# A change to a kernel

A Trainium2 kernel in raw Bass. Each change is traced through the code before it is run; then its result is given, and at the end why.

## The inputs

The reference program's inputs, by name, type and shape:

~~~text
L0_attn_x: float32 [4, 1024, 256]
L0_attn_Wq: float32 [256, 256]
L0_attn_Wk: float32 [256, 64]
L0_attn_Wv: float32 [256, 64]
L0_attn_Wo: float32 [256, 256]
L0_ffn_router_weight: float32 [16, 256]
L0_ffn_router_bias: float32 [16]
L0_ffn_w_gate: float32 [16, 128, 256]
L0_ffn_w_up: float32 [16, 128, 256]
L0_ffn_w_down: float32 [16, 256, 128]
~~~

## The kernel

This version passes the check below. Parts that the changes do not touch are left out, as marked.

~~~python
from contextlib import ExitStack
import concourse.bass as bass
from concourse import mybir
F32 = mybir.dt.float32
F32R = mybir.dt.float32r
BF16 = mybir.dt.bfloat16
ALU = mybir.AluOpType
ACT = mybir.ActivationFunctionType
AX_X = mybir.AxisListType.X
P = 128
BANK = 512
LN_EPS = 1e-5
ROUTED_SCALE = 2.5
NEG_INF = -1.0e9
Q_PARTS = (0, 0, 1, 1, 0, 2)
K_PARTS = (0, 1, 0, 1, 2, 0)
def build_layer(nc, x, wq, wk, wv, wo, wr, bias, wg, wu, wd, out):
    NB, SEQ, D = x.shape
    T = NB * SEQ
    NT = T // P
    KC = D // P
    KV = wk.shape[1]
    HD = 16
    NH = D // HD
    NG = KV // HD
    REP = NH // NG
    E, _, I = wg.shape
    EG, PG = 4, E // 4
    NBLK = T // BANK
    TB = BANK // P
    SCALE = float(HD) ** -0.5
    NPART = len(Q_PARTS)
    KROWS = NPART * HD
    NGRP = NB * NG
    KT = SEQ // P
# ... lines 36 to 61 stand in the diff
        ident = sb("ident", [P, P], F32)
        ident_bf = sb("ident_bf", [P, P], BF16)
        bias_sb = sb("bias_sb", [P, E], F32)
# ... lines 65 to 70 stand in the diff
        wa_lo = sb("wa_lo", [P, KC, WA], F32R, sa)
        wo_sb = sb("wo_sb", [P, KC, D], F32, sa)
        xn = sb("xn", [P, TB, D], F32, sa)
        stats = sb("stats", [P, NT, 6], F32, sa)
        mv = sb("mv", [P, NT, 2], F32, sa)
        var_eps = sb("var_eps", [P, NT], F32, sa)
        std = sb("std", [P, NT], F32, sa)
# ... lines 78 to 84 stand in the diff
        num_sb = sb("num_sb", [P, 2, KC, BANK], F32, sc)
        den_sb = sb("den_sb", [P, 2, KC, BANK], F32, sc)
# ... lines 87 to 117 stand in the diff
        h = [sb(f"h{p}", [P, BANK], F32, se) for p in range(2)]
        h_hi = [sb(f"h_hi{p}", [P, BANK], F32R, se) for p in range(2)]
        h_lo = [sb(f"h_lo{p}", [P, BANK], F32R, se) for p in range(2)]
# ... lines 121 to 124 left out
        consts = sem("consts")
        wa_hi_done, wa_lo_done = sem("wa_hi_done"), sem("wa_lo_done")
        ln_step = sem("ln_step")
        ve_done, std_done, xn_done = sem("ve_done"), sem("std_done"), sem("xn_done")
# ... lines 129 to 137 stand in the diff
        st_done, exp_done, pv_done = sem("st_done"), sem("exp_done"), sem("pv_done")
        o_done, o_stored = sem("o_done"), sem("o_stored")
        scores_done, route = sem("scores_done"), sem("route")
        attn_loaded = [sem("attn_loaded0"), sem("attn_loaded1")]
        rden_done, attn_done, ahi_done, alo_done = sem("rden_done"), sem("attn_done"), sem("ahi_done"), sem("alo_done")
        y_done, acc_done = sem("y_done"), sem("acc_done")
        we_loaded = [sem("we_loaded0"), sem("we_loaded1")]
        whi_done, wlo_done = sem("whi_done"), sem("wlo_done")
        g_done, u_done, silu_done = sem("g_done"), sem("u_done"), sem("silu_done")
        h_done, hhi_done, hlo_done = sem("h_done"), sem("hhi_done"), sem("hlo_done")
# ... lines 148 to 161 stand in the diff
                last = pe.matmul(psum, l, r, start=(i == 0), stop=(i == len(terms) - 1))
            return last
        block = ctx.enter_context(nc.Block())
        @block.sync
        def _(sp):
            for c in range(NBLK):
                sp.dma_start(X[:, TB * c:TB * (c + 1), :], x_t[:, TB * c:TB * (c + 1), :]).then_inc(x_loaded[c], 16)
# ... lines 169 to 231 stand in the diff
                             wg[bass.ds(e, 1), :, :].rearrange("e (k p) i -> p (e k) i", p=P)).then_inc(we_loaded[p], 16)
                sp.dma_start(w[:, KC * I:2 * KC * I].rearrange("p (k i) -> p k i", k=KC),
                             wu[bass.ds(e, 1), :, :].rearrange("e (k p) i -> p (e k) i", p=P)).then_inc(we_loaded[p], 16)
                sp.dma_start(w[:, 2 * KC * I:WE],
                             wd[bass.ds(e, 1), :, :].rearrange("e i d -> i (e d)")).then_inc(we_loaded[p], 16)
            load_attn(0)
# ... lines 238 to 261 stand in the diff
                               pattern=[[1, EG], [-1, EG]], channel_multiplier=0).then_inc(consts, 1)
            for n in range(NBLK):
# ... lines 264 to 285 stand in the diff
                if n >= 1:
                    pool.wait_ge(ahi_done, n)
# ... lines 288 to 290 left out
        def _(act):
# ... lines 292 to 304 left out
            for c in range(NBLK):
                if c + 1 < NBLK:
                    root(c + 1)
# ... lines 308 to 326 stand in the diff
            act.activation(scores[:, :, :], logits[:, :, :], ACT.Sigmoid).then_inc(scores_done, 1)
            def exps(n):
                for s in range(STEPS):
                    for r in range(REP):
                        u = REP * s + r
                        if r == 0:
                            act.wait_ge(pv_done, STEPS * n + s - 1 + PV0)
                        act.wait_ge(st_done, UNITS * n + u + 1)
# ... lines 335 to 344 stand in the diff
                act.activation(w_hi[p][:, :], w_raw[p][:, :], ACT.Copy).then_inc(whi_done, 1)
            def silu(k, par, first=False):
                act.wait_ge(g_done, k + 1)
                if not first:
                    act.wait_ge(h_done, k - 1)
                act.activation(act_g[par][:, :], banks[par][:, :], ACT.Silu).then_inc(silu_done, 1)
# ... lines 351 to 380 stand in the diff
                step[0] += 1
                dve.wait_ge(s, step[0])
            def ln_stats(c):
# ... lines 384 to 386 left out
                for t in tiles:
                    last = dve.bn_stats(stats[:, t, :], X[:, t, :])
# ... lines 389 to 393 left out
            def ln_apply(c):
# ... lines 395 to 402 left out
                for i in range(TB):
                    t = TB * c + i
                    if c >= 1:
                        dve.wait_ge(tp_done, 2 * (c - 1) + i // 2 + 1)
# ... lines 407 to 413 stand in the diff
            dve.wait_ge(wa_hi_done, 2)
# ... lines 415 to 467 stand in the diff
            c_lo, c_hi = choice[:, :, :, 0:PG:2], choice[:, :, :, 1:PG:2]
            pair_max = work1[:, :, 0:2 * EG].rearrange("p t (g e) -> p t g e", g=EG)
# ... lines 470 to 472 left out
            first, second, third = small[:, 0, :, :], small[:, 1, :, :], small[:, 2, :, :]
# ... lines 474 to 517 left out
            r_(dve.tensor_reduce(cnt[:, 0, :], above, AX_X, ALU.add))
            r_(dve.tensor_scalar(cnt[:, 0, :], cnt[:, 0, :], 1e-20, None, ALU.add))
# ... lines 520 to 542 stand in the diff
            def gated(k, par, first=False):
                dve.wait_ge(u_done, k + 1)
                dve.wait_ge(silu_done, k + 1)
                if not first:
                    dve.wait_ge(hhi_done, k - 1)
                    dve.wait_ge(hlo_done, k - 1)
                dve.tensor_tensor(h[par][:, :], banks[2 + par][:, :], act_g[par][:, :], ALU.mult).then_inc(h_done, 1)
# ... lines 550 to 565 stand in the diff
                        final = last and p == 1
# ... lines 567 to 577 stand in the diff
                for q in range(2 * c, 2 * c + 2):
                    if q >= 2:
                        pe.wait_ge(lo_done, q - 1)
                    for t in range(2):
                        pe.wait_ge(xn_done, 2 * q + t + 1)
                        for k in range(KC):
                            at = 2 * P * k + P * t
# ... lines 585 to 588 left out
            def project(c):
                sl = slice(BANK * c, BANK * (c + 1))
                pe.wait_ge(lo_done, 2 * c + 2)
                if c == 0:
                    pe.wait_ge(wa_lo_done, 2)
                for j in range(3):
                    if c >= 1:
                        pe.wait_ge(rest_done, 3 * (c - 1) + j + 1)
                    M = P if j < 2 else KV
                    lhs = [(wa_hi[:, k, P * j:P * j + M], wa_lo[:, k, P * j:P * j + M]) for k in range(KC)]
                    three(pe, banks[2 + j][0:M, :], lhs, [xT(k, sl) for k in range(KC)]).then_inc(qk_done, 1)
                if c >= 2:
                    pe.wait_ge(vr_read, 2 * (c - 1))
                for t in range(TB):
                    at = BANK * c + P * t
# ... lines 604 to 680 stand in the diff
                sl = slice(BANK * blk, BANK * (blk + 1))
                rhs = [xT(c, sl) for c in range(KC)]
                for m, (read, done) in enumerate(((silu_done, g_done), (h_done, u_done))):
                    if not first:
                        pe.wait_ge(read, k - 1)
                    at = KC * I * m
                    lhs = [(w_hi[p][:, at + I * c:at + I * (c + 1)], w_lo[p][:, at + I * c:at + I * (c + 1)]) for c in range(KC)]
# ... lines 688 to 705 stand in the diff
                        final = last and p == 1
                        if not (final and j == NBLK - 1):
                            if j == NBLK - 1:
# ... lines 709 to 719 stand in the diff
    import concourse.bacc as bacc
    from concourse.bass_utils import run_bass_kernel_spmd
# ... lines 722 to 734 left out
~~~

## The check

Each version is built for the chip and then run in the instruction-level simulator with its race detector on. The run must end, and the outputs must be finite and agree with the reference within bounds. A version can fail by a data race, a semaphore race, a deadlock, NaN or inf, wrong values, a read of memory that it has not written, or a refusal by the build. The simulator fills memory that was never written with NaN and refuses most reads of bytes that still belong to an earlier tile.

## Change 1, to the kernel above

~~~diff
--- before.py
+++ after.py
@@ -36,26 +36,29 @@
     QB = SEQ // BANK
     STEPS = QB * KT
     UNITS = STEPS * REP
-    MX_FIRST, MX_PER = 3, 6
+    PAIRS = REP * KT
+    MX_STEPS = 13
+    RING = 3
     WA = D + 2 * KV + E
     VR = KV + E
     WE = KC * I * 2 + D
     x_t = x.rearrange("b s d -> (b s) d").rearrange("(t p) d -> p t d", p=P)
     out_t = out.rearrange("b s d -> (b s) d").rearrange("(t p) d -> p t d", p=P)
-    q_parts = nc.dram_tensor("q_parts", [3, D, T], BF16, kind="Internal").ap()
-    k_parts = nc.dram_tensor("k_parts", [3, KV, T], BF16, kind="Internal").ap()
-    attn_num = nc.dram_tensor("attn_num", [D, T], F32, kind="Internal").ap()
-    attn_sum = nc.dram_tensor("attn_sum", [D, T], F32, kind="Internal").ap()
+    q_parts = nc.dram_tensor("q_parts", [3, NB * D, SEQ], BF16, kind="Internal").ap()
+    k_parts = nc.dram_tensor("k_parts", [3, NB * KV, SEQ], BF16, kind="Internal").ap()
+    attn_num = nc.dram_tensor("attn_num", [NB * D, SEQ], F32, kind="Internal").ap()
+    attn_sum = nc.dram_tensor("attn_sum", [NB * D, SEQ], F32, kind="Internal").ap()
     with ExitStack() as ctx:
         def sb(name, shape, dt, scope=ctx):
             return scope.enter_context(nc.sbuf_tensor(name, shape, dt))
         def sem(name):
             return ctx.enter_context(nc.semaphore(name))
-        banks = [ctx.enter_context(nc.psum_tensor(f"bank{i}", [P, BANK], F32)) for i in range(8)]
+        psum = ctx.enter_context(nc.psum_tensor("psum", [P, 8 * BANK], F32))
+        banks = [psum[:, BANK * i:BANK * (i + 1)] for i in range(8)]
         X = sb("X", [P, NT, D], F32)
         xT_hi = sb("xT_hi", [P, KC, T], F32R)
         xT_lo = sb("xT_lo", [P, KC, T], F32R)
-        V_all = sb("V_all", [P, NT, NG, 2 * HD], F32)
+        V_all = sb("V_all", [P, NGRP, KT, HD], F32)
         logits = sb("logits", [P, NT, E], F32)
         scores = sb("scores", [P, NT, E], F32)
         combine = sb("combine", [P, NT, E], F32)
@@ -65,6 +68,8 @@
         earlier = sb("earlier", [P, EG, EG], F32)
         wo_hi = sb("wo_hi", [P, KC, D], F32R)
         wo_lo = sb("wo_lo", [P, KC, D], F32R)
+        w_raw = [sb(f"w_raw{p}", [P, WE], F32) for p in range(2)]
+        cnt = sb("cnt", [P, 3, NT], F32)
         sa = ExitStack()
         wa = sb("wa", [P, KC, WA], F32, sa)
         wa_hi = sb("wa_hi", [P, KC, WA], F32R, sa)
@@ -78,7 +83,7 @@
         rstd0 = sb("rstd0", [P, NT], F32, sa)
         newton = sb("newton", [P, NT], F32, sa)
         rstd = sb("rstd", [P, NT], F32, sa)
-        part = [[sb(f"part{i}_{j}", [P, 2, BANK], BF16, sa) for j in range(3)] for i in range(3)]
+        part = [[sb(f"part{i}_{j}", [P, BANK], BF16, sa) for j in range(3)] for i in range(3)]
         rest = [sb(f"rest_{j}", [P, BANK], F32, sa) for j in range(3)]
         sa.close()
         sc = ExitStack()
@@ -87,31 +92,33 @@
         attn = sb("attn", [P, KC, BANK], F32, sc)
         attn_hi = sb("attn_hi", [P, KC, BANK], F32R, sc)
         attn_lo = sb("attn_lo", [P, KC, BANK], F32R, sc)
-        choice = sb("choice", [P, NT, EG, PG], F32, sc)
-        work1 = sb("work1", [P, NT, E], F32, sc)
-        work2 = sb("work2", [P, NT, E], F32, sc)
-        work3 = sb("work3", [P, NT, E], F32, sc)
-        top8 = sb("top8", [P, NT, 8], F32, sc)
-        gsc = sb("gsc", [P, NT, EG], F32, sc)
-        small = sb("small", [P, 4, NT, EG], F32, sc)
-        cnt = sb("cnt", [P, 3, NT], F32, sc)
         sc.close()
         sa2 = ExitStack()
-        hold = sb("hold", [P, 10700], F32, sa2)
+        hold = sb("hold", [P, 8200], F32, sa2)
         bb = ExitStack()
-        QS = [sb(f"QS{p}", [P, REP, SEQ], BF16, bb) for p in range(2)]
-        KS = [sb(f"KS{p}", [P, SEQ], BF16, bb) for p in range(2)]
-        V = [sb(f"V{p}", [P, KT, 2 * HD], F32, bb) for p in range(2)]
+        QS = [sb("QS0", [P, REP, SEQ], BF16, bb)]
+        KS = [sb(f"KS{p}", [P, SEQ], BF16, bb) for p in range(RING)]
+        V = [sb(f"V{p}", [P, KT, 2 * HD], F32, bb) for p in range(RING)]
         probs = [sb(f"probs{p}", [P, REP, BANK], F32, bb) for p in range(2)]
+        qmax = sb("qmax", [P, PAIRS], F32, bb)
+        mrest = sb("mrest", [P, PAIRS], F32, bb)
+        mparts = sb("mparts", [P, 3, PAIRS], BF16, bb)
+        mrows = sb("mrows", [3 * PAIRS, P], BF16, bb)
         O_sb = sb("O_sb", [P, QB, BANK], F32, bb)
-        umax = sb("umax", [P, UNITS], F32, bb)
-        qmax = sb("qmax", [P, UNITS // 2], F32, bb)
-        mrest = sb("mrest", [P, UNITS // 2], F32, bb)
-        mparts = sb("mparts", [P, 3, UNITS // 2], BF16, bb)
-        mrows = sb("mrows", [3 * UNITS // 2, P], BF16, bb)
+        b2 = ExitStack()
+        QS += [sb(f"QS{p}", [P, REP, SEQ], BF16, b2) for p in range(1, RING)]
+        b2.close()
+        rt = ExitStack()
+        choice = sb("choice", [P, NT, EG, PG], F32, rt)
+        work1 = sb("work1", [P, NT, E], F32, rt)
+        work2 = sb("work2", [P, NT, E], F32, rt)
+        work3 = sb("work3", [P, NT, E], F32, rt)
+        top8 = sb("top8", [P, NT, 8], F32, rt)
+        gsc = sb("gsc", [P, NT, EG], F32, rt)
+        small = sb("small", [P, 4, NT, EG], F32, rt)
+        rt.close()
         bb.close()
         se = ExitStack()
-        w_raw = [sb(f"w_raw{p}", [P, WE], F32, se) for p in range(2)]
         w_hi = [sb(f"w_hi{p}", [P, WE], F32R, se) for p in range(2)]
         w_lo = [sb(f"w_lo{p}", [P, WE], F32R, se) for p in range(2)]
         act_g = [sb(f"act_g{p}", [P, BANK], F32, se) for p in range(2)]
@@ -129,9 +136,10 @@
         tp_done, hi_done, lo_done = sem("tp_done"), sem("hi_done"), sem("lo_done")
         qk_done, vr_done, vr_read = sem("qk_done"), sem("vr_done"), sem("vr_read")
         p1_done, rest_done, p2_done, p3_done = sem("p1_done"), sem("rest_done"), sem("p2_done"), sem("p3_done")
-        parts_stored = [sem("parts_stored0"), sem("parts_stored1")]
-        stacks_loaded, negmax_loaded = sem("stacks_loaded"), sem("negmax_loaded")
-        v_loaded = [sem("v_loaded0"), sem("v_loaded1")]
+        parts_stored = sem("parts_stored")
+        stacks_loaded = [sem(f"stacks_loaded{p}") for p in range(RING)]
+        v_loaded = [sem(f"v_loaded{p}") for p in range(RING)]
+        negmax_loaded = sem("negmax_loaded")
         mx_done, mx_read = sem("mx_done"), sem("mx_read")
         chain = sem("chain")
         mparts_done, mT_done, mrows_done = sem("mparts_done"), sem("mT_done"), sem("mrows_done")
@@ -148,14 +156,16 @@
         stored = sem("stored")
         EXP0 = UNITS
         PV0 = 2
-        O0 = 2
+        O0 = 1
         def ring_before(u):
             if u >= 3:
                 return u - 2
             return max(v for v in range(UNITS) if v % 3 == u) + 1 - UNITS
-        def mx_units(step):
-            lo = (step - MX_FIRST) * MX_PER
-            return range(max(lo, 0), min(max(lo + MX_PER, 0), UNITS)) if step >= MX_FIRST else range(0)
+        def mx_pairs(step):
+            s0, s1 = min(step, MX_STEPS), min(step + 1, MX_STEPS)
+            return range(PAIRS * s0 // MX_STEPS, PAIRS * s1 // MX_STEPS)
+        def turn(k):
+            return k + (k + 1) // 2 if isinstance(k, int) and k < 2 * NBLK else k + NBLK
         def three(pe, psum, lhs, rhs):
             terms = [(l, r) for (lh, ll), (rh, rl) in zip(lhs, rhs) for l, r in ((lh, rh), (lh, rl), (ll, rh))]
             for i, (l, r) in enumerate(terms):
@@ -169,63 +179,53 @@
             for n in range(NBLK):
                 for j in range(3):
                     M = P if j < 2 else KV
-                    dst = q_parts[:, P * j:P * (j + 1), :] if j < 2 else k_parts
+                    dst, row = (q_parts, D * (n // 2) + P * j) if j < 2 else (k_parts, KV * (n // 2))
                     for i in range(3):
                         sp.wait_ge((p1_done, p2_done, p3_done)[i], 3 * n + j + 1)
-                        sp.dma_start(dst[i, :, BANK * n:BANK * (n + 1)],
-                                     part[i][j][0:M, n % 2, :]).then_inc(parts_stored[n % 2], 16)
-            def load_stacks(b, g, p):
-                q0, t0 = g * (REP * HD), b * SEQ
+                        sp.dma_start(dst[i, row:row + M, BANK * (n % 2):BANK * (n % 2 + 1)],
+                                     part[i][j][0:M, :]).then_inc(parts_stored, 16)
+            def load_stacks(m, p):
                 for s, (i, j) in enumerate(zip(Q_PARTS, K_PARTS)):
                     sp.dma_start(QS[p][HD * s:HD * (s + 1), :, :],
-                                 q_parts[i, bass.ds(q0, REP * HD), bass.ds(t0, SEQ)].rearrange("(h d) t -> d h t", d=HD)
-                                 ).then_inc(stacks_loaded, 16)
+                                 q_parts[i, bass.ds(m * (REP * HD), REP * HD), :].rearrange("(h d) t -> d h t", d=HD)
+                                 ).then_inc(stacks_loaded[p], 16)
                     sp.dma_start(KS[p][HD * s:HD * (s + 1), :],
-                                 k_parts[j, bass.ds(g * HD, HD), bass.ds(t0, SEQ)]).then_inc(stacks_loaded, 16)
-            def load_v(b, g, p):
-                sp.dma_start(V[p][:, :, :], V_all[:, bass.ds(b * KT, KT), bass.ds(g, 1), :].rearrange("p t g d -> p t (g d)")
+                                 k_parts[j, bass.ds(m * HD, HD), :]).then_inc(stacks_loaded[p], 16)
+            def load_v(m, p):
+                sp.dma_start(V[p][:, :, 0:HD], V_all[:, bass.ds(m, 1), :, :].rearrange("p m t d -> p (m t) d")
                              ).then_inc(v_loaded[p], 16)
-            def negmax(n, p):
-                sp.wait_ge(mrows_done, n + 1)
+            def negmax(m, p):
+                sp.wait_ge(mrows_done, m + 1)
                 sp.dma_start(QS[p][KROWS:KROWS + 3, :, :].rearrange("a h (t q) -> a (h t) q", q=P),
                              mrows[:, :]).then_inc(negmax_loaded, 16)
-            for p in range(2):
-                sp.wait_ge(parts_stored[p], 16 * 9 * NBLK // 2)
+            def next_loads(n, p):
+                sp.wait_ge(st_done, UNITS * n + UNITS)
+                sp.wait_ge(parts_stored, 16 * 9 * NBLK)
+                load_stacks(n + RING, p)
+                sp.wait_ge(pv_done, STEPS * n + STEPS + PV0)
+                sp.wait_ge(vr_read, 2 * NBLK)
+                load_v(n + RING, p)
+            sp.wait_ge(parts_stored, 16 * 9 * NBLK)
             sp.wait_ge(vr_read, 2 * NBLK)
-            sp.wait_ge(consts, 4)
-            load_stacks(0, 0, 0)
-            load_v(0, 0, 0)
-            sp.wait_ge(stacks_loaded, 16 * 2 * NPART)
-            load_stacks(0, 1, 1)
-            load_v(0, 1, 1)
+            for p in range(RING):
+                load_stacks(p, p)
+                load_v(p, p)
             negmax(0, 0)
-            def group_io(b, half, p, nb=None, nhalf=None, more_max=True):
-                n = b * NG + half * 2 + p
-                if more_max:
-                    negmax(n + 1, 1 - p)
-                if nb is not None:
-                    sp.wait_ge(st_done, UNITS * n + UNITS)
-                    for par in range(2):
-                        sp.wait_ge(parts_stored[par], 16 * 9 * NBLK // 2)
-                    load_stacks(nb, nhalf * 2 + p, p)
-                    sp.wait_ge(pv_done, STEPS * n + STEPS + PV0)
-                    sp.wait_ge(vr_read, 2 * NBLK)
-                    load_v(nb, nhalf * 2 + p, p)
-            with sp.Fori(0, NB - 1) as b:
-                for half in range(2):
-                    for p in range(2):
-                        group_io(b, half, p, b + half, 1 - half)
-            b = NB - 1
-            for p in range(2):
-                group_io(b, 0, p, b, 1)
-            group_io(b, 1, 0)
-            group_io(b, 1, 1, more_max=False)
-            sp.wait_ge(o_stored, 16 * 2 * REP * NGRP)
-            num_v = attn_num.rearrange("(k p) t -> p k t", p=P)
-            den_v = attn_sum.rearrange("(k p) t -> p k t", p=P)
+            with sp.Fori(0, NGRP // RING - 1) as i:
+                for p in range(RING):
+                    negmax(RING * i + p + 1, (p + 1) % RING)
+                    next_loads(RING * i + p, p)
+            for n in range(NGRP - 1 - RING, NGRP - 1):
+                negmax(n + 1, (n + 1) % RING)
+                if n + RING < NGRP:
+                    next_loads(n, n % RING)
+            num_v = attn_num.rearrange("(b k p) t -> b p k t", p=P, k=KC)
+            den_v = attn_sum.rearrange("(b k p) t -> b p k t", p=P, k=KC)
             def load_attn(n):
-                sp.dma_start(num_sb[:, n % 2, :, :], num_v[:, :, BANK * n:BANK * (n + 1)]).then_inc(attn_loaded[n % 2], 16)
-                sp.dma_start(den_sb[:, n % 2, :, :], den_v[:, :, BANK * n:BANK * (n + 1)]).then_inc(attn_loaded[n % 2], 16)
+                b, cols = n // 2, slice(BANK * (n % 2), BANK * (n % 2 + 1))
+                sp.wait_ge(o_stored, 16 * 2 * REP * NG * (b + 1))
+                sp.dma_start(num_sb[:, n % 2, :, :], num_v[b, :, :, cols]).then_inc(attn_loaded[n % 2], 16)
+                sp.dma_start(den_sb[:, n % 2, :, :], den_v[b, :, :, cols]).then_inc(attn_loaded[n % 2], 16)
             def load_expert(e, p):
                 w = w_raw[p]
                 sp.dma_start(w[:, 0:KC * I].rearrange("p (k i) -> p k i", k=KC),
@@ -238,24 +238,29 @@
             load_attn(1)
             load_expert(0, 0)
             load_expert(1, 1)
+            def refill(e, p):
+                sp.wait_ge(whi_done, e - 1)
+                sp.wait_ge(wlo_done, e - 1)
+                load_expert(e, p)
             for n in range(2, NBLK):
                 sp.wait_ge(attn_done, n - 1)
                 load_attn(n)
-            with sp.Fori(0, E // 2 - 1) as i:
+                if n <= 3:
+                    refill(n, n - 2)
+            with sp.Fori(2, E // 2) as i:
                 for p in range(2):
-                    sp.wait_ge(whi_done, 2 * i + p + 1)
-                    sp.wait_ge(wlo_done, 2 * i + p + 1)
-                    load_expert(2 * i + 2 + p, p)
+                    refill(2 * i + p, p)
             for n in range(NBLK):
-                sp.wait_ge(acc_done, NT + TB * ((E - 1) * NBLK + n + 1))
+                sp.wait_ge(acc_done, TB * (turn((E - 1) * NBLK + n) + 1))
                 sp.dma_start(out_t[:, TB * n:TB * (n + 1), :], X[:, TB * n:TB * (n + 1), :]).then_inc(stored, 16)
             sp.wait_ge(stored, 16 * NBLK)
         @block.gpsimd
         def _(pool):
             pool.memset(ident[:, :], 0.0).then_inc(consts, 1)
             pool.memset(earlier[:, :, :], 1.0).then_inc(consts, 1)
-            pool.memset(V_all[:, :, :, HD:2 * HD], 1.0).then_inc(consts, 1)
-            pool.wait_ge(consts, 3)
+            for p in range(RING):
+                pool.memset(V[p][:, :, HD:2 * HD], 1.0).then_inc(v_loaded[p], 16)
+            pool.wait_ge(consts, 2)
             pool.affine_select(out=ident[:, :], in_=ident[:, :], compare_op=ALU.not_equal, fill=1.0, base=0,
                                pattern=[[-1, P]], channel_multiplier=1).then_inc(consts, 1)
             pool.affine_select(out=earlier[:, :, :], in_=earlier[:, :, :], compare_op=ALU.is_gt, fill=0.0, base=0,
@@ -264,22 +269,18 @@
                 for j in range(3):
                     M = P if j < 2 else KV
                     u = 3 * n + j
-                    if n >= 2:
-                        pool.wait_ge(parts_stored[n % 2], 16 * 9 * (n // 2))
+                    if n >= 1:
+                        pool.wait_ge(parts_stored, 16 * 9 * n)
                     pool.wait_ge(p2_done, u + 1)
                     pool.wait_ge(rest_done, u + 1)
-                    pool.tensor_tensor(part[2][j][0:M, n % 2, :], rest[j][0:M, :], part[1][j][0:M, n % 2, :],
+                    pool.tensor_tensor(part[2][j][0:M, :], rest[j][0:M, :], part[1][j][0:M, :],
                                        ALU.subtract).then_inc(p3_done, 1)
-            def store(n, b, g):
+            with pool.Fori(0, NGRP) as n:
                 pool.wait_ge(o_done, 2 * n + 2 + O0)
                 for r in range(REP):
-                    rows = bass.ds(g * (REP * HD) + r * HD, HD)
                     for dst, at in ((attn_num, 2 * HD * r), (attn_sum, 2 * HD * r + HD)):
-                        pool.dma_start(dst[rows, bass.ds(b * SEQ, SEQ)],
-                                     O_sb[at:at + HD, :, :]).then_inc(o_stored, 16)
-            with pool.Fori(0, NB) as b:
-                for g in range(NG):
-                    store(b * NG + g, b, g)
+                        pool.dma_start(dst[bass.ds(n * (REP * HD) + r * HD, HD), :],
+                                       O_sb[at:at + HD, :, :]).then_inc(o_stored, 16)
             for n in range(NBLK):
                 pool.wait_ge(attn_loaded[n % 2], 32 * (n // 2 + 1))
                 pool.wait_ge(rden_done, n + 1)
@@ -308,19 +309,19 @@
                 for q in range(2 * c, 2 * c + 2):
                     act.wait_ge(tp_done, q + 1)
                     act.activation(xT_hi[:, :, 2 * P * q:2 * P * (q + 1)],
-                                   banks[q % 2][:, :].rearrange("p (k t) -> p k t", k=KC), ACT.Copy).then_inc(hi_done, 1)
+                                   banks[q % 2].rearrange("p (k t) -> p k t", k=KC), ACT.Copy).then_inc(hi_done, 1)
                 for j in range(3):
                     M = P if j < 2 else KV
                     u = 3 * c + j
-                    if c >= 2:
-                        act.wait_ge(parts_stored[c % 2], 16 * 9 * (c // 2))
+                    if c >= 1:
+                        act.wait_ge(parts_stored, 16 * 9 * c)
                     act.wait_ge(qk_done, u + 1)
-                    act.activation(part[0][j][0:M, c % 2, :], banks[2 + j][0:M, :], ACT.Copy).then_inc(p1_done, 1)
+                    act.activation(part[0][j][0:M, :], banks[2 + j][0:M, :], ACT.Copy).then_inc(p1_done, 1)
                     act.wait_ge(rest_done, u + 1)
-                    act.activation(part[1][j][0:M, c % 2, :], rest[j][0:M, :], ACT.Copy).then_inc(p2_done, 1)
+                    act.activation(part[1][j][0:M, :], rest[j][0:M, :], ACT.Copy).then_inc(p2_done, 1)
                 act.wait_ge(vr_done, c + 1)
                 vr = banks[5 + c % 2][:, 0:TB * VR].rearrange("p (t n) -> p t n", t=TB)
-                act.activation(V_all[:, TB * c:TB * (c + 1), :, 0:HD],
+                act.activation(V_all[:, NG * (c // 2):NG * (c // 2 + 1), TB * (c % 2):TB * (c % 2 + 1), :].rearrange("p g t d -> p t g d"),
                                vr[:, :, 0:KV].rearrange("p t (g d) -> p t g d", d=HD), ACT.Copy).then_inc(vr_read, 1)
                 act.activation(logits[:, TB * c:TB * (c + 1), :], vr[:, :, KV:VR], ACT.Copy).then_inc(vr_read, 1)
             act.wait_ge(vr_read, 2 * NBLK)
@@ -335,10 +336,10 @@
                         act.activation(probs[s % 2][:, r, :], banks[u % 3][:, :], ACT.Exp, scale=SCALE).then_inc(exp_done, 1)
             with act.Fori(0, NGRP) as n:
                 exps(n)
-            for n in range(NBLK):
+            def hi_of_attn(n):
                 act.wait_ge(attn_done, n + 1)
                 if n >= 1:
-                    act.wait_ge(y_done, 2 * n)
+                    act.wait_ge(y_done, 2 * turn(2 * n - 2) + 4)
                 act.activation(attn_hi[:, :, :], attn[:, :, :], ACT.Copy).then_inc(ahi_done, 1)
             def w_split(p, loads):
                 act.wait_ge(we_loaded[p], loads)
@@ -351,30 +352,34 @@
             def hi_of_h(k, par, first=False):
                 act.wait_ge(h_done, k + 1)
                 if not first:
-                    act.wait_ge(y_done, 2 * (k - 1) + 2 * NBLK)
+                    act.wait_ge(y_done, 2 * turn(k - 2) + 2)
                 act.activation(h_hi[par][:, :], h[par][:, :], ACT.Copy).then_inc(hhi_done, 1)
+            act.wait_ge(pv_done, STEPS * NGRP + PV0)
             w_split(0, 48)
             silu(0, 0, True)
             hi_of_h(0, 0, True)
-            def expert_pair(i, last):
+            def expert_pair(i, last=False, first=False):
                 for p in range(2):
                     for j in range(NBLK):
                         k = 2 * NBLK * i + NBLK * p + j
                         final = last and p == 1
                         if j == 1 and not final:
-                            act.wait_ge(y_done, 2 * (2 * NBLK * i + NBLK * p) + 2 * NBLK)
+                            act.wait_ge(y_done, 2 * turn(max(k - 2, 0) if first else k - 2) + 2)
                             w_split(1 - p, 48 * i + 48 * p + 48)
                         if not (final and j == NBLK - 1):
-                            silu(k + 1, (j + 1) % 2)
-                            hi_of_h(k + 1, (j + 1) % 2)
-            with act.Fori(0, E // 2 - 1) as i:
-                expert_pair(i, False)
-            expert_pair(E // 2 - 1, True)
+                            silu(k + 1, (j + 1) % 2, first and k == 0)
+                            hi_of_h(k + 1, (j + 1) % 2, first and k == 0)
+                        if first and j % 2 == 0:
+                            hi_of_attn(k // 2)
+            expert_pair(0, first=True)
+            with act.Fori(1, E // 2 - 1) as i:
+                expert_pair(i)
+            expert_pair(E // 2 - 1, last=True)
         @block.vector
         def _(dve):
             dve.memset(KS[0][KROWS:P, :], 1.0).then_inc(exp_done, EXP0)
             dve.memset(KS[1][KROWS:P, :], 1.0).then_inc(pv_done, PV0)
-            dve.memset(cnt[:, 0, :], 0.0).then_inc(o_done, O0)
+            dve.memset(KS[2][KROWS:P, :], 1.0).then_inc(o_done, O0)
             step = [0]
             def link(ins, s=ln_step):
                 ins.then_inc(s, 1)
@@ -407,7 +412,7 @@
                     dve.tensor_scalar(xn[:, i, :], X[:, t, :], mv[:, t, 0:1], rstd[:, t:t + 1],
                                       ALU.subtract, ALU.mult).then_inc(xn_done, 1)
             ln_stats(0)
-            dve.wait_ge(consts, 5)
+            dve.wait_ge(consts, 4)
             dve.tensor_copy(ident_bf[:, :], ident[:, :]).then_inc(consts, 1)
             ln_stats(1)
             ln_apply(0)
@@ -415,53 +420,54 @@
             dve.tensor_tensor(wa_lo[:, :, :], wa[:, :, :], wa_hi[:, :, :].bitcast(F32), ALU.subtract).then_inc(wa_lo_done, 1)
             dve.tensor_tensor(wo_lo[:, :, :], wo_sb[:, :, :], wo_hi[:, :, :].bitcast(F32), ALU.subtract).then_inc(wa_lo_done, 1)
             for c in range(NBLK):
+                for q in range(2 * c, 2 * c + 2):
+                    dve.wait_ge(hi_done, q + 1)
+                    cols = slice(2 * P * q, 2 * P * (q + 1))
+                    dve.tensor_tensor(xT_lo[:, :, cols], banks[q % 2].rearrange("p (k t) -> p k t", k=KC),
+                                      xT_hi[:, :, cols].bitcast(F32), ALU.subtract).then_inc(lo_done, 1)
                 if c + 2 < NBLK:
                     ln_stats(c + 2)
                 if c + 1 < NBLK:
                     ln_apply(c + 1)
-                for q in range(2 * c, 2 * c + 2):
-                    dve.wait_ge(hi_done, q + 1)
-                    cols = slice(2 * P * q, 2 * P * (q + 1))
-                    dve.tensor_tensor(xT_lo[:, :, cols], banks[q % 2][:, :].rearrange("p (k t) -> p k t", k=KC),
-                                      xT_hi[:, :, cols].bitcast(F32), ALU.subtract).then_inc(lo_done, 1)
                 for j in range(3):
                     M = P if j < 2 else KV
                     u = 3 * c + j
                     dve.wait_ge(p1_done, u + 1)
                     if c >= 1:
                         dve.wait_ge(p3_done, u - 2)
-                    dve.tensor_tensor(rest[j][0:M, :], banks[2 + j][0:M, :], part[0][j][0:M, c % 2, :],
+                    dve.tensor_tensor(rest[j][0:M, :], banks[2 + j][0:M, :], part[0][j][0:M, :],
                                       ALU.subtract).then_inc(rest_done, 1)
-            def maxima(n):
-                for u in range(UNITS):
-                    dve.wait_ge(mx_done, UNITS * n + u + 1)
-                    dve.tensor_reduce(umax[:, u:u + 1], banks[3 + u % 3][:, :], AX_X, ALU.max).then_inc(mx_read, 1)
-                dve.wait_ge(mx_read, UNITS * n + UNITS)
-                dve.tensor_reduce(qmax[:, :], umax[:, :].rearrange("p (q h) -> p q h", h=2), AX_X, ALU.max).then_inc(chain, 1)
-                dve.wait_ge(chain, 4 * n + 1)
+            def maxima(m, between=None):
+                for v in range(PAIRS):
+                    dve.wait_ge(mx_done, PAIRS * m + v + 1)
+                    at = BANK * (3 + 2 * (v % 2))
+                    dve.tensor_reduce(qmax[:, v:v + 1], psum[:, at:at + 2 * BANK], AX_X, ALU.max).then_inc(mx_read, 1)
+                    if between is not None and v == mx_pairs(KT)[-1]:
+                        output(between, 0)
+                dve.wait_ge(mx_read, PAIRS * m + PAIRS)
                 dve.tensor_scalar(mparts[:, 0, :], qmax[:, :], -1.0, None, ALU.mult).then_inc(chain, 1)
-                dve.wait_ge(chain, 4 * n + 2)
+                dve.wait_ge(chain, 3 * m + 1)
                 dve.scalar_tensor_tensor(out=mrest[:, :], in0=qmax[:, :], scalar=-1.0, in1=mparts[:, 0, :],
                                          op0=ALU.mult, op1=ALU.subtract).then_inc(chain, 1)
-                dve.wait_ge(chain, 4 * n + 3)
+                dve.wait_ge(chain, 3 * m + 2)
                 dve.tensor_copy(mparts[:, 1, :], mrest[:, :]).then_inc(chain, 1)
-                dve.wait_ge(chain, 4 * n + 4)
+                dve.wait_ge(chain, 3 * m + 3)
                 dve.tensor_tensor(mparts[:, 2, :], mrest[:, :], mparts[:, 1, :], ALU.subtract).then_inc(mparts_done, 1)
-                dve.wait_ge(mT_done, n + 1)
-                dve.wait_ge(negmax_loaded, 16 * n)
-                dve.tensor_copy(mrows[:, :], banks[5][0:3 * UNITS // 2, 0:P // 2].bitcast(BF16)).then_inc(mrows_done, 1)
-            def outputs(n):
-                for qb in range(QB):
-                    dve.wait_ge(pv_done, STEPS * n + KT * (qb + 1) + PV0)
-                    dve.wait_ge(o_stored, 16 * 2 * REP * n)
-                    dve.tensor_copy(O_sb[:, qb, :], banks[6 + qb][:, :]).then_inc(o_done, 1)
+                dve.wait_ge(mT_done, m + 1)
+                dve.wait_ge(negmax_loaded, 16 * m)
+                dve.tensor_copy(mrows[:, :], banks[3][0:3 * PAIRS, 0:P // 2].bitcast(BF16)).then_inc(mrows_done, 1)
+            def output(n, qb):
+                dve.wait_ge(pv_done, STEPS * n + KT * (qb + 1) + PV0)
+                dve.wait_ge(o_stored, 16 * 2 * REP * n)
+                dve.tensor_copy(O_sb[:, qb, :], banks[7]).then_inc(o_done, 1)
             maxima(0)
             with dve.Fori(0, NGRP - 1) as n:
-                maxima(n + 1)
-                outputs(n)
+                maxima(n + 1, n)
+                output(n, 1)
             step[0] = 0
             r_ = lambda ins: link(ins, route)
             dve.wait_ge(scores_done, 1)
+            dve.wait_ge(st_done, UNITS * (NGRP - 1))
             sc4 = scores[:, :, :].rearrange("p t (g e) -> p t g e", g=EG)
             b4 = bias_sb[:, :].rearrange("p (a g e) -> p a g e", a=1, g=EG).broadcast_to([P, NT, EG, PG])
             r_(dve.tensor_tensor(choice[:, :, :, :], sc4, b4, ALU.add))
@@ -520,23 +526,28 @@
             r_(dve.reciprocal(cnt[:, 2, :], cnt[:, 0, :]))
             r_(dve.tensor_scalar(cnt[:, 2, :], cnt[:, 2, :], ROUTED_SCALE, None, ALU.mult))
             r_(dve.tensor_tensor(combine[:, :, :], above, cnt[:, 2, :].unsqueeze(2).broadcast_to([P, NT, E]), ALU.mult))
-            outputs(NGRP - 1)
+            output(NGRP - 1, 0)
+            output(NGRP - 1, 1)
             def inverse(n):
                 dve.wait_ge(attn_loaded[n % 2], 32 * (n // 2 + 1))
                 dve.reciprocal(den_sb[:, n % 2, :, :], den_sb[:, n % 2, :, :]).then_inc(rden_done, 1)
-            inverse(0)
-            for n in range(NBLK):
+            def lo_of_attn(n):
                 dve.wait_ge(ahi_done, n + 1)
                 if n >= 1:
-                    dve.wait_ge(y_done, 2 * n)
+                    dve.wait_ge(y_done, 2 * turn(2 * n - 2) + 4)
                 dve.tensor_tensor(attn_lo[:, :, :], attn[:, :, :], attn_hi[:, :, :].bitcast(F32), ALU.subtract).then_inc(alo_done, 1)
-                if n + 1 < NBLK:
-                    inverse(n + 1)
+            def y(turns, t):
+                return banks[4 + 2 * (turns % 2) + t // 2][:, D * (t % 2):D * (t % 2 + 1)]
+            added = {}
+            def add_attn(n):
+                r = turn(2 * n) + 1
                 for t in range(TB):
-                    dve.wait_ge(y_done, 2 * n + t // 2 + 1)
+                    dve.wait_ge(y_done, 2 * r + t // 2 + 1)
+                    if n in added:
+                        dve.wait_ge(acc_done, TB * added[n] + t + 1)
                     xt = X[:, TB * n + t, :]
-                    dve.tensor_tensor(xt, banks[4 + 2 * (n % 2) + t // 2][:, D * (t % 2):D * (t % 2 + 1)], xt,
-                                      ALU.add).then_inc(acc_done, 1)
+                    dve.tensor_tensor(xt, y(r, t), xt, ALU.add).then_inc(acc_done, 1)
+                added[n] = r
             def w_split(p, count):
                 dve.wait_ge(whi_done, count)
                 dve.tensor_tensor(w_lo[p][:, :], w_raw[p][:, :], w_hi[p][:, :].bitcast(F32), ALU.subtract).then_inc(wlo_done, 1)
@@ -550,16 +561,23 @@
                 dve.wait_ge(hhi_done, k + 1)
                 dve.tensor_tensor(h_lo[par][:, :], h[par][:, :], h_hi[par][:, :].bitcast(F32), ALU.subtract).then_inc(hlo_done, 1)
             def add_expert(k, j, e):
+                r = turn(k)
                 for t in range(TB):
-                    dve.wait_ge(y_done, 2 * NBLK + 2 * k + t // 2 + 1)
-                    dve.wait_ge(acc_done, TB * k + t + 1)
+                    dve.wait_ge(y_done, 2 * r + t // 2 + 1)
+                    if not isinstance(k, int):
+                        dve.wait_ge(acc_done, TB * r + t - TB)
+                    elif j in added:
+                        dve.wait_ge(acc_done, TB * added[j] + t + 1)
                     tile = TB * j + t
-                    dve.scalar_tensor_tensor(out=X[:, tile, :], in0=banks[4 + 2 * (j % 2) + t // 2][:, D * (t % 2):D * (t % 2 + 1)],
+                    dve.scalar_tensor_tensor(out=X[:, tile, :], in0=y(r if isinstance(r, int) else j, t),
                                              scalar=combine[:, tile, bass.ds(e, 1)], in1=X[:, tile, :],
                                              op0=ALU.mult, op1=ALU.add).then_inc(acc_done, 1)
+                if isinstance(r, int):
+                    added[j] = r
+            inverse(0)
             w_split(0, 1)
             gated(0, 0, True)
-            def expert_pair(i, last):
+            def expert_pair(i, last=False, first=False):
                 for p in range(2):
                     for j in range(NBLK):
                         k = 2 * NBLK * i + NBLK * p + j
@@ -567,11 +585,21 @@
                         if j == 1 and not final:
                             w_split(1 - p, 2 * i + p + 2)
                         if not (final and j == NBLK - 1):
-                            gated(k + 1, (j + 1) % 2)
+                            gated(k + 1, (j + 1) % 2, first and k == 0)
+                        if first and j % 2 == 0:
+                            lo_of_attn(k // 2)
+                        if first and j % 2 == 1 and k // 2 + 1 < NBLK:
+                            inverse(k // 2 + 1)
                         add_expert(k, j, 2 * i + p)
-            with dve.Fori(0, E // 2 - 1) as i:
-                expert_pair(i, False)
-            expert_pair(E // 2 - 1, True)
+                        if first and j % 2 == 0:
+                            add_attn(k // 2)
+            expert_pair(0, first=True)
+            added.clear()
+            with dve.Fori(1, E // 2 - 1) as i:
+                expert_pair(i)
+            for j in range(NBLK):
+                added[j] = turn((E - 3) * NBLK + j)
+            expert_pair(E // 2 - 1, last=True)
         @block.tensor
         def _(pe):
             def transposes(c):
@@ -604,77 +632,74 @@
                     rhs = [(wa_hi[:, k, D + KV:WA], wa_lo[:, k, D + KV:WA]) for k in range(KC)]
                     last = three(pe, banks[5 + c % 2][:, VR * t:VR * (t + 1)], [xT(k, slice(at, at + P)) for k in range(KC)], rhs)
                 last.then_inc(vr_done, 1)
-            pe.wait_ge(consts, 6)
+            pe.wait_ge(consts, 5)
             transposes(0)
             for c in range(NBLK):
+                project(c)
                 if c + 1 < NBLK:
                     transposes(c + 1)
-                project(c)
-            def max_unit(n, p, u):
-                hq, half = u // 2, u % 2
-                head, qt = hq // KT, hq % KT
-                if isinstance(n, int) and n == 0:
-                    if u >= 3:
-                        pe.wait_ge(mx_read, ring_before(u))
-                else:
-                    pe.wait_ge(mx_read, UNITS * n + ring_before(u))
-                pe.matmul(banks[3 + u % 3][:, :], QS[p][0:KROWS, head, P * qt:P * (qt + 1)],
-                          KS[p][0:KROWS, BANK * half:BANK * (half + 1)], start=True, stop=True).then_inc(mx_done, 1)
-            def turn_maxima(n):
-                pe.wait_ge(mparts_done, n + 1)
-                pe.transpose(banks[5][0:3 * UNITS // 2, 0:P // 2].bitcast(BF16),
+            def max_pair(m, p, v):
+                head, qt = v // KT, v % KT
+                if not isinstance(m, int) or m > 0 or v >= 2:
+                    pe.wait_ge(mx_read, PAIRS * m + v - 1)
+                    if v == 0:
+                        pe.wait_ge(mrows_done, m)
+                for half in range(2):
+                    last = pe.matmul(banks[3 + 2 * (v % 2) + half], QS[p][0:KROWS, head, P * qt:P * (qt + 1)],
+                                     KS[p][0:KROWS, BANK * half:BANK * (half + 1)], start=True, stop=True)
+                last.then_inc(mx_done, 1)
+            def turn_maxima(m):
+                pe.wait_ge(mparts_done, m + 1)
+                pe.transpose(banks[3][0:3 * PAIRS, 0:P // 2].bitcast(BF16),
                              mparts[:, :, :].rearrange("p a q -> p (a q)"), ident_bf[:, :]).then_inc(mT_done, 1)
-            def values(n, p, s):
-                qb, kt = s // KT, s % KT
+            def values(n, i, p, s):
+                kt = s % KT
                 pe.wait_ge(exp_done, UNITS * n + REP * (s + 1) + EXP0)
                 if kt == 0:
-                    pe.wait_ge(o_done, 2 * n + qb - 1 + O0)
+                    pe.wait_ge(o_done, 2 * n + s // KT - 1 + O0)
                 if s == 0:
-                    pe.wait_ge(v_loaded[p], 8 * n - 8 * p + 16)
+                    pe.wait_ge(v_loaded[p], 16 * i + 32)
                 for r in range(REP):
-                    last = pe.matmul(banks[6 + qb][2 * HD * r:2 * HD * (r + 1), :], V[p][:, kt, :], probs[s % 2][:, r, :],
+                    last = pe.matmul(banks[7][2 * HD * r:2 * HD * (r + 1), :], V[p][:, kt, :], probs[s % 2][:, r, :],
                                      start=(kt == 0), stop=(kt == KT - 1))
                 last.then_inc(pv_done, 1)
-            def attend(n, p, more):
+            def attend(n, i, p, more=True):
+                p1, i1 = (p + 1) % RING, i + (p + 1) // RING
+                if more:
+                    pe.wait_ge(stacks_loaded[p1], 16 * 2 * NPART * i1 + 16 * 2 * NPART)
+                pe.wait_ge(negmax_loaded, 16 * n + 16)
                 for s in range(STEPS):
                     qb, kt = s // KT, s % KT
-                    mx = list(mx_units(s)) if more else []
-                    if mx and mx[0] == 0:
-                        pe.wait_ge(stacks_loaded, 16 * 2 * NPART * n + 16 * 2 * NPART * 2)
+                    mx = list(mx_pairs(s)) if more else []
                     for r in range(REP):
                         u = REP * s + r
-                        if u == 0:
-                            pe.wait_ge(negmax_loaded, 16 * n + 16)
                         pe.wait_ge(exp_done, UNITS * n + ring_before(u) + EXP0)
-                        pe.matmul(banks[u % 3][:, :], KS[p][0:KROWS + 3, P * kt:P * (kt + 1)],
+                        pe.matmul(banks[u % 3], KS[p][0:KROWS + 3, P * kt:P * (kt + 1)],
                                   QS[p][0:KROWS + 3, r, BANK * qb:BANK * (qb + 1)], start=True, stop=True).then_inc(st_done, 1)
-                        if mx and r < 3:
-                            max_unit(n + 1, 1 - p, mx.pop(0))
+                        if mx and r >= 1:
+                            max_pair(n + 1, p1, mx.pop(0))
                         if r == 2 and s > 0:
-                            values(n, p, s - 1)
-                    for u in mx:
-                        max_unit(n + 1, 1 - p, u)
+                            values(n, i, p, s - 1)
                     if more and s == STEPS - 2:
                         turn_maxima(n + 1)
-                values(n, p, STEPS - 1)
-            pe.wait_ge(stacks_loaded, 16 * 2 * NPART)
-            for u in range(UNITS):
-                max_unit(0, 0, u)
+                values(n, i, p, STEPS - 1)
+            pe.wait_ge(stacks_loaded[0], 16 * 2 * NPART)
+            for v in range(PAIRS):
+                max_pair(0, 0, v)
             turn_maxima(0)
-            with pe.Fori(0, NGRP // 2 - 1) as i:
-                for p in range(2):
-                    attend(2 * i + p, p, True)
-            attend(NGRP - 2, 0, True)
-            attend(NGRP - 1, 1, False)
-            pe.wait_ge(o_done, 2 * NGRP + O0)
-            for n in range(NBLK):
+            with pe.Fori(0, NGRP // RING) as i:
+                for p in range(RING):
+                    attend(RING * i + p, i, p)
+            attend(NGRP - 1, NGRP // RING, 0, False)
+            def project_attn(n):
                 pe.wait_ge(alo_done, n + 1)
+                r = turn(2 * n) + 1
                 for t in range(TB):
-                    if n >= 2 and t % 2 == 0:
-                        pe.wait_ge(acc_done, TB * (n - 2) + t + 2)
+                    if r >= 2 and t % 2 == 0:
+                        pe.wait_ge(acc_done, TB * (r - 2) + t + 2)
                     lhs = [(attn_hi[:, k, P * t:P * (t + 1)], attn_lo[:, k, P * t:P * (t + 1)]) for k in range(KC)]
                     rhs = [(wo_hi[:, k, :], wo_lo[:, k, :]) for k in range(KC)]
-                    last = three(pe, banks[4 + 2 * (n % 2) + t // 2][:, D * (t % 2):D * (t % 2 + 1)], lhs, rhs)
+                    last = three(pe, banks[4 + 2 * (r % 2) + t // 2][:, D * (t % 2):D * (t % 2 + 1)], lhs, rhs)
                     if t % 2:
                         last.then_inc(y_done, 1)
             def gate_up(k, blk, p, par, first=False):
@@ -688,18 +713,21 @@
                     three(pe, banks[2 * m + par][:, :], lhs, rhs).then_inc(done, 1)
             def down(k, j, p):
                 pe.wait_ge(hlo_done, k + 1)
+                r = turn(k)
                 for t in range(TB):
-                    if t % 2 == 0:
-                        pe.wait_ge(acc_done, TB * k + NT - 2 * TB + t + 2)
+                    if t % 2 == 0 and not (isinstance(r, int) and r < 2):
+                        pe.wait_ge(acc_done, TB * r - 2 * TB + t + 2)
                     sl = slice(P * t, P * (t + 1))
                     at = 2 * KC * I
-                    last = three(pe, banks[4 + 2 * (j % 2) + t // 2][:, D * (t % 2):D * (t % 2 + 1)],
+                    par = r % 2 if isinstance(r, int) else j % 2
+                    last = three(pe, banks[4 + 2 * par + t // 2][:, D * (t % 2):D * (t % 2 + 1)],
                                  [(h_hi[j % 2][:, sl], h_lo[j % 2][:, sl])], [(w_hi[p][:, at:WE], w_lo[p][:, at:WE])])
                     if t % 2:
                         last.then_inc(y_done, 1)
+            pe.wait_ge(o_done, 2 * NGRP + O0)
             pe.wait_ge(wlo_done, 1)
             gate_up(0, 0, 0, 0, True)
-            def expert_pair(i, last):
+            def expert_pair(i, last=False, first=False):
                 for p in range(2):
                     for j in range(NBLK):
                         k = 2 * NBLK * i + NBLK * p + j
@@ -709,11 +737,14 @@
                                 pe.wait_ge(wlo_done, 2 * i + p + 2)
                                 gate_up(k + 1, 0, 1 - p, 0)
                             else:
-                                gate_up(k + 1, j + 1, p, (j + 1) % 2)
+                                gate_up(k + 1, j + 1, p, (j + 1) % 2, first and k == 0)
                         down(k, j, p)
-            with pe.Fori(0, E // 2 - 1) as i:
-                expert_pair(i, False)
-            expert_pair(E // 2 - 1, True)
+                        if first and j % 2 == 0:
+                            project_attn(k // 2)
+            expert_pair(0, first=True)
+            with pe.Fori(1, E // 2 - 1) as i:
+                expert_pair(i)
+            expert_pair(E // 2 - 1, last=True)
 def kernel(L0_attn_x, L0_attn_Wq, L0_attn_Wk, L0_attn_Wv, L0_attn_Wo, L0_ffn_router_weight, L0_ffn_router_bias,
            L0_ffn_w_gate, L0_ffn_w_up, L0_ffn_w_down):
     import numpy as np
~~~

### Trace

1. Hunks in order.
   - Constants: `PAIRS`, `MX_STEPS`, `RING = 3`. DRAM scratch becomes batch-major. PSUM becomes one tensor, with `banks[i]` as slices. `V_all` becomes [P, NGRP, KT, HD].
   - SBUF: `w_raw` and `cnt` become permanent, `part` has one buffer, `hold` is 8200, QS/KS/V have three slots, and the routing scratch overlays QS1/QS2.
   - Semaphores: one `parts_stored`; per-slot `stacks_loaded` and `v_loaded`; `O0` goes 2 -> 1.
   - SP: ring loads and per-batch `load_attn`.
   - Pool: V ones, single `part`, stores over `n`.
   - ACT: attention splits inside the first expert pair.
   - DVE: `KS[2]` memset, pair maxima, `output` from `banks[7]`, `turn` counts.
   - PE: `max_pair` on banks 3-6, `values` on bank 7, `project_attn` interleaved.

2. Shapes. Two D-wide tiles fill a bank, so D=256 and KC=2. 2·HD·REP=128 gives REP=4, NG=4, KV=64. `n // 2` blocks per batch gives SEQ=1024, KT=8, QB=2, STEPS=16, UNITS=64, PAIRS=32. The tail `attend(NGRP - 1, NGRP // RING, 0, False)` needs NGRP%3=1. NB=4 fits: NGRP=16, NBLK=8, NT=32. I=128 and E=16 fit the space (step 3).

3. Space, bytes per partition.
   - Phase `sa`: 9600+2048+4096+768+256+640+9216+6144 = 32768, under `hold` at 32800. `sc` is 28672.
   - Permanent: 32768+65536+8192+6144+512+256+64+64+4096+6144+384 = 124160.
   - `bb` with QS1/QS2: 24576+6144+3072+16384+704+4096 = 54976.
   - The sum is 211936, under about 208 KiB, and below the earlier layout's 212592 by the same count. Space closes.

4. Does the single `part` buffer race with its stores? ACT waits `parts_stored, 16 * 9 * c` before writing block c, and Pool does the same. Block c stores need `p1_done` of c, which comes after that wait, so no later DMA can fill the count. Closed.

5. Ring loads. `load_stacks(n + RING, p)` follows `st_done >= 64n+64`, when every reader of slot p for group n has finished. PE waits `stacks_loaded[p1] >= 192*i1+192`: group 1 waits 192 on slot 1, group 3 waits 384 on slot 0 (two loads), group 15 waits 192·6=1152 (six loads). Rows `m*64` equal 256b+64g, and `m*16` equals 64b+16g. Closed.

6. V ones. The Pool memset adds 16 to `v_loaded[p]` and the first load adds 16. PE waits `16 * i + 32`, so both are needed at i=0. The next load waits for `pv_done` of the old group. The Trainium skill's "DMA: Bandwidth & Descriptors" advises a dedicated semaphore that is zero at first DMA use, which this departs from; the sum still cannot be met early. That leaves a small doubt only about a builder rule.

7. Routing overlay. `choice` and the rest lie over QS1/QS2. DVE waits `st_done, UNITS * (NGRP - 1)` = 960, past groups 13 (slot 1) and 14 (slot 2). Group 15 uses QS0, as does its maxima pass. Closed.

8. Pair maxima. v even uses banks 3,4 and v odd uses 5,6. PE waits `mx_read >= 32m+v-1`, i.e. the read of v-2. The transpose into bank 3 waits `mparts_done`, after all reads; the next v=0 waits `mrows_done, m`. One DVE read across two banks is allowed by the Trainium skill ("Advanced Engine Details and Errata"). Closed.

9. Bank 7. Earlier, `banks[6 + qb]` alternated, so the bank's prior user was output (n-1, qb), number 2n+qb-1 counted from one, which the wait matched. Now both halves use `banks[7]`:
   `pe.wait_ge(o_done, 2 * n + s // KT - 1 + O0)`
   The prior user is now the output just before, number 2n+qb. The seed is `memset(KS[2]...).then_inc(o_done, O0)` with O0=1. For n=0, qb=1 (s=8) the needed value is 1+1=2, while the wait is 0+1-1+1=1. The memset alone satisfies it.

10. Does something else order `output(0, 0)` before `values(0, ..., 8)`? That call sits in step 9 at r==2.
    - On DVE, `output(between, 0)` follows the reduce of `mx_pairs(KT)[-1]`. Step 8 covers 32·8//13=19 to 32·9//13=22, i.e. pairs 19,20,21, so the output comes after pair 21 and before pair 22.
    - Step 9 has pairs 22 and 23, popped at r=1 and r=2. Pair 22 waits `mx_read >= 32m+21` (reads through 20). Pair 23 waits 32m+22 (reads through 21). Neither covers the output.
    - The first wait that would is pair 24's (read of 22), in step 10, after `values(8)`.
    - `exp_done` comes from ACT, whose waits are `pv_done` and `st_done`; neither comes from the DVE copy. The Pool stores gate DVE, not PE.
    So PE's `start=True` matmuls into bank 7 and DVE's `tensor_copy(O_sb[:, 0, :], banks[7])` are unordered. The same holds for later groups at qb=1.

11. Is the qb=0 boundary covered? For n=1, s=0 the wait is 2 and the needed value 3. Values run at step 1 r==2, after pair 2 (step 1 holds pairs 2 and 3), which waits for read 0 of the next maxima. DVE issues that read after `output(0, 1)` on its FIFO queue. That ordering comes only through the maxima stream. In the last group `more=False` removes it: `values(15, ..., 0)` waits 30, met by the memset and 29 outputs, while `output(14, 1)` is the thirtieth. A second unordered pair exists there.

12. Consequence. PE may write the bank while DVE reads it. The Trainium skill's PSUM page says TensorE write with VectorE read on one bank and quadrant is a collision and must be guarded by a semaphore. Timing is tight: after read 21, DVE starts the copy while PE has only pair 23 and the pending exponent wait before the four value matmuls.

13. Expert turns. `turn` gives 0,2,3,5,6,... for k<16, with attention at 1,4,7,...; turn(15)=23 and turn(16)=24=16+8. For expert-loop k the parity equals j%2. `down` waits TB·(r-2)+t+2, covering the prior user of its bank, and `project_attn` the same. `y_done` at `2 * turn(k - 2) + 2` covers h buffers. Final `acc_done` is TB·(turn+1). Closed.

14. Per-batch `load_attn(n)` waits `o_stored >= 128(b+1)`; stores of batch b+1 could add to the count early only if issued before batch b's have all landed. DVE waits `o_stored >= 32·... = 16*2*REP*n` before each O_sb copy, so group n+1 stores follow all of group n's. Closed.

15. Weighing. Space, ring counts, overlay and turns hold. The bank 7 wait is one short: nothing orders the DVE copy of half 0 before the PE matmuls of half 1, from the first group on, and the last group's qb=0 repeats it. The missing edge exists on every schedule, so the race detector is expected to report it in group 0. Wrong values would be only a possible follow-on.

Verdict before the run: it fails with a data race (chance of passing: 5 in 100).

### Result

The version failed with a data race.

~~~text
PsumBankConflict: PSUM bank conflict (core 0): PE WRITE(psum) and the earlier DVE READ(psum) both use PSUM bank 7, partitions 0-31, and nothing orders them: the earlier instruction is DVE instruction #250 and engine PE is only synchronized with DVE instructions through #249.
Prior Instruction I-2261 : DVE TensorCopy wait:S[o_stored]>=R[DVE_tmp_2258] out=[dt.float32@O_sb_set:[[1024, 128], [1, 512]]] in=[dt.float32@psum_set+3584:[[4096, 128], [1, 512]]]  update:S[o_done]++1
Current Instruction I-5103 :  PE Matmult wait:S[o_done]>=R[PE_tmp_5100] out=[dt.float32@psum_set+3584:[[4096, 32], [1, 512]]] in=[dt.float32@probs0_set:[[2048, 128], [1, 512]], dt.float32@V0_set:[[256, 128], [1, 32]]] start_tensor_calc=True stop_tensor_calc=False tile_size=(128, 32) tile_position=(0, 0) 
~~~

## Trying a fix

Step 9 of the trace found this fault. The message's prior DVE TensorCopy is `output`, and the current PE Matmult is `values` with `start=True`, both on bank 7, whose `o_done` wait is one short. Raising that wait by one covers both boundaries, including step 11's last group.

~~~diff
--- before.py
+++ after.py
@@ -657,5 +657,5 @@
                 pe.wait_ge(exp_done, UNITS * n + REP * (s + 1) + EXP0)
                 if kt == 0:
-                    pe.wait_ge(o_done, 2 * n + s // KT - 1 + O0)
+                    pe.wait_ge(o_done, 2 * n + s // KT + O0)
                 if s == 0:
                     pe.wait_ge(v_loaded[p], 16 * i + 32)
~~~

The wait now counts the seed and all 2n + qb earlier copies. The new risk is a deadlock. `output(n, 0)` needs `values` of step 7 and reads through pair 21, all issued before step 9 reaches `values(8)`; `output(n, 1)` needs only group n and earlier stores. Group 15 waits for its half-0 copy behind routing, which needs `st_done` 960 and no group-15 matmul. Later phases, never reached, remain the larger doubt. Chance of passing: 83 in 100.

The patched version passed the check.

The run confirms the raised wait and its count; the patched version was not run on a chip. It cures the fault and adds no more order than bank 7 needs. In the last group, `values(15, ..., 8)` now waits for a copy queued behind routing, so that call and the value matmuls after it no longer overlap routing. Part of the routing code is left out above; that it needs no group-15 matmul rests on those lines, and the passing run bears it out. The forecast's "needs only group n and earlier stores" is too narrow: `output(n, 1)` is also queued behind `maxima(n + 1)`.

## Why change 1 failed

The deciding rule is the Trainium skill's PSUM page: a TensorE write that overlaps a VectorE read in one bank and quadrant raises `PSUM_COLLISION` and can corrupt the read. With no order between the two, the `start=True` matmuls could also overwrite half 0 before the copy reads it. Either way a run on the chip can copy wrong data into `O_sb` (not run). Before the change, `banks[6 + qb]` alternated, and the -1 named the right previous reader, output (n-1, qb).

The trace in hindsight. The forecast before the first run was right. Steps 9 and 10 decided it.

Step 14 is false at "`o_stored >= 128(b+1)`": 16·2·REP·NG is 16·2·4·4 = 512, so the wait is 512(b+1), and 128 is one group's stores. Its conclusion stands, since DVE waits 128n before each copy of group n.

Step 2 took NB=4, I=128 and E=16 as a fit; the sums of step 3 rest on them, and the number 15 of the last group rests on NB=4.

The second unordered pair, in step 11, comes from the same wait; there 31 is needed, and the patched line supplies it. The builder doubt of step 6 is settled for build and simulator: the same seeds passed in the patched version.

To carry over. When alternating buffers, such as these PSUM banks, are merged into one, recompute each reuse wait from the new previous reader of that buffer, seed included, and check whether waits on other semaphores actually reach that reader.
